# A change to a kernel

A Trainium2 kernel in Tile for eight cores. Each change is traced through the code before it is run; then its result is given, and at the end why.

## The kernel

This version passes the check below. Parts that the changes do not touch are left out, as marked.

~~~python
import contextlib
import numpy as np
import ml_dtypes
from concourse import mybir
import concourse.bass as bass
import concourse.tile as tile
from concourse.replica_groups import get_cc_xor_peer_info
from concourse.kernels.custom_comms.mesh import tile_mesh_allgather_device, tile_mesh_alltoall_device
F32 = mybir.dt.float32
BF = mybir.dt.bfloat16
F16 = mybir.dt.float16
I32 = mybir.dt.int32
AF = mybir.ActivationFunctionType
OP = mybir.AluOpType
AX = mybir.AxisListType
PE = mybir.EngineType.PE
ACT = mybir.EngineType.Activation
NCORES = 8
NB = 4
S = 1024
SEG = 16
L = S // SEG
WU = 32
NCOL = SEG * NB
GR = 8
CC = GR * NCOL
LAG, NIT = 3, 18
H_TOL = 2.0 ** -8
M_TOL = 1.0e-4
BIG = 1.0e30
CLAMP = 1.0e29
DECAY = float(np.exp(np.float32(-0.1)))
GROUPS = [list(range(8))]
ORD = [(0, 0), (1, 1), (1, 0), (0, 2), (1, 2), (2, 0), (0, 1), (0, 3),
       (1, 3), (2, 2), (2, 1), (2, 3), (3, 0), (3, 1), (3, 3), (3, 2)]
LAST = {m: [o for o in ORD if o[0] == m][-1] for m in range(4)}
def input_shard_spec():
    c8 = ("core_a", "core_b", "hbm")
    return {"x": (c8, None, None, None),
            "L1_ffn_weight1": (c8, None, None),
            "L1_ffn_weight2": (c8, None, None)}
def _consts():
# ... lines 43 to 60 left out
    for b in range(NB):
        for sg in range(SEG):
            dmask[b * SEG + sg, sg] = 1.0
            for par in range(2):
                perm[par * 64 + b * SEG + sg, par, b * SEG + sg] = 1.0
            if sg:
                perm[b * SEG + sg - 1, 2, b * SEG + sg] = 1.0
    return g, np.concatenate([m0, m1, m2], axis=1), grow.reshape(128, 256), perm, dmask
def kernel(tc, ins, outs):
    nc = tc.nc
# ... lines 71 to 81 left out
def _col(ap):
    return ap.rearrange("(p o) -> p o", o=1)
def _rowv(ap):
    return ap.rearrange("(o f) -> o f", o=1)
def _body(tc, nc, ins, out, kp, g_t, mask_t, grow_t, id_bf_t, id_h_t, perm_t, dmask_t):
    V, A, G, T = nc.vector, nc.scalar, nc.gpsimd, nc.tensor
    X = kp.tile([128, NB, S], BF, name="X")
    xin = ins["x"].rearrange("b c h w -> b c (h w)")
    for b in range(NB):
        (nc.sync if b % 2 == 0 else nc.scalar).dma_start(out=X[:, b, :], in_=xin[b])
    epsc = kp.tile([128, 1], F32, name="epsc")
    V.memset(epsc[:], 1e-5)
    dum = kp.tile([128, 1], F32, name="dum")
    A.activation(dum[:], epsc[:], AF.Sqrt)
    idb = kp.tile([128, 128], BF, name="idb")
    idh = kp.tile([128, 128], F16, name="idh")
    nc.scalar.dma_start(out=idb[:], in_=id_bf_t[:, :])
    nc.scalar.dma_start(out=idh[:], in_=id_h_t[:, :])
    def colv(name, key=None):
        t = kp.tile([128, 1], F32, name=name + "_c")
        nc.gpsimd.dma_start(out=t[:], in_=_col(ins[key or name]))
        return t
    gamma, beta = colv("L0_conv_gamma"), colv("L0_conv_beta")
    bq, bk = colv("L1_attn_bq"), colv("L1_attn_bk")
    bo_r = kp.tile([1, 128], BF, name="bo_r")
    nc.sync.dma_start(out=bo_r[:], in_=_rowv(ins["L1_attn_bo"]))
    boB = kp.tile([128, 128], F32, name="boB")
    WsB = kp.tile([128, 128], F32, name="WsB")
    wsum = kp.tile([128, 1], F32, name="wsum")
    bs_c = kp.tile([128, 1], F32, name="bs_c")
    perm = kp.tile([128, 3, 128], F32, name="perm")
    nc.sync.dma_start(out=perm[:], in_=perm_t[:, :, :])
    dmask = kp.tile([64, 16], BF, name="dmask")
    nc.sync.dma_start(out=dmask[:], in_=dmask_t[:, :])
    b_in = kp.tile([128, 2], F32, name="b_in")
    nc.gpsimd.dma_start(out=b_in[:], in_=ins["L0_conv_b_in"].rearrange("(m p) -> p m", p=128))
    bh2 = kp.tile([128, 2, 4], F32, name="bh2")
    nc.gpsimd.dma_start(out=bh2[:, 0, :], in_=ins["L0_conv_b_ih"].rearrange("(m p) -> p m", p=128))
    nc.gpsimd.dma_start(out=bh2[:, 1, :], in_=ins["L0_conv_b_hh"].rearrange("(m p) -> p m", p=128))
    bh = kp.tile([128, 4], F32, name="bh")
    ws_r = kp.tile([1, 129], BF, name="ws_r")
    nc.sync.dma_start(out=ws_r[:, 0:128], in_=ins["L1_attn_Ws"].rearrange("p o -> o p"))
    nc.sync.dma_start(out=ws_r[:, 128:129], in_=_col(ins["L1_attn_bs"]))
    bv_c = kp.tile([128, 1], BF, name="bv_c")
    nc.sync.dma_start(out=bv_c[:], in_=_col(ins["L1_attn_bv"]))
    Wq = kp.tile([128, 128], BF, name="Wq")
    Wk = kp.tile([128, 128], BF, name="Wk")
    nc.sync.dma_start(out=Wq[:], in_=ins["L1_attn_Wq"][:, :])
    nc.sync.dma_start(out=Wk[:], in_=ins["L1_attn_Wk"][:, :])
    maskc = kp.tile([128, 640], BF, name="maskc")
    nc.sync.dma_start(out=maskc[:], in_=mask_t[:, :])
    grow0 = kp.tile([128, 8, 32], BF, name="grow0")
    nc.sync.dma_start(out=grow0[:], in_=grow_t[:, :].rearrange("p (n s) -> p n s", s=32))
    bqs = kp.tile([128, 1], F32, name="bqs")
    ones_bf = kp.tile([128, 128], BF, name="ones_bf")
    V.memset(ones_bf[:], 1.0)
    ones_f = kp.tile([128, 1], F32, name="ones_f")
    V.memset(ones_f[:], 1.0)
    e0 = kp.tile([128, 128], BF, name="e0")
    G.memset(e0[:], 0.0)
    G.memset(e0[0:1, :], 1.0)
    bout_p = kp.tile([128, 128], BF, name="bout_p")
    G.memset(bout_p[:], 0.0)
    nc.sync.dma_start(out=bout_p[0:1, :], in_=_rowv(ins["L0_conv_b_out"]))
    WinT = kp.tile([128, 256], BF, name="WinT")
    WihT = kp.tile([128, 2, 512], BF, name="WihT")
    WhhT = kp.tile([128, 4, 512], BF, name="WhhT")
    WoutT = kp.tile([128, 4, 128], BF, name="WoutT")
    gwz = kp.tile([128, 2, 128], BF, name="gwz")
    Wvo = kp.tile([128, 128], F16, name="Wvo")
    bvo = kp.tile([128, 128], BF, name="bvo")
    G.memset(bvo[:], 0.0)
    b1T = kp.tile([128, 4, 8], F32, name="b1T")
    b2T = kp.tile([128, 8], F32, name="b2T")
    Acoef = kp.tile([128, NB], F32, name="Acoef")
    Bcoef = kp.tile([128, NB], F32, name="Bcoef")
    with tc.sbuf_pool(name="hd", bufs=1) as hp, tc.psum_pool(name="hps", bufs=1) as pp:
        Gm = hp.tile([128, 128], F32, name="Gm")
        nc.scalar.dma_start(out=Gm[:], in_=g_t[:, :])
        w_hh = hp.tile([128, 4, 512], BF, name="w_hh")
        nc.scalar.dma_start(out=w_hh[:], in_=ins["L0_conv_w_hh"].rearrange("(m p) k -> p m k", p=128))
        w_ih = hp.tile([128, 4, 256], BF, name="w_ih")
        nc.scalar.dma_start(out=w_ih[:], in_=ins["L0_conv_w_ih"].rearrange("(m p) k -> p m k", p=128))
        w_in = hp.tile([128, 2, 128], BF, name="w_in")
        nc.scalar.dma_start(out=w_in[:], in_=ins["L0_conv_w_in"].rearrange("(m p) k -> p m k", p=128))
        w_out = hp.tile([128, 512], BF, name="w_out")
        nc.scalar.dma_start(out=w_out[:], in_=ins["L0_conv_w_out"][:, :])
        Wv = hp.tile([128, 128], BF, name="Wv")
        nc.scalar.dma_start(out=Wv[:], in_=ins["L1_attn_Wv"][:, :])
        Wo = hp.tile([128, 128], BF, name="Wo")
        nc.scalar.dma_start(out=Wo[:], in_=ins["L1_attn_Wo"][:, :])
        gw = hp.tile([64, 128], BF, name="gw")
        nc.scalar.dma_start(out=gw[:], in_=ins["L1_ffn_gate_w"][:, :])
        b1r = hp.tile([8, 512], BF, name="b1r")
        nc.scalar.dma_start(out=b1r[:], in_=ins["L1_ffn_weight1"][:, 128, :])
        b2r = hp.tile([8, 128], BF, name="b2r")
        nc.scalar.dma_start(out=b2r[:], in_=ins["L1_ffn_weight2"][:, 512, :])
        st = hp.tile([128, NB, 2, 6], F32, name="st")
        mv = hp.tile([128, NB, 2], F32, name="mv")
        q2 = hp.tile([128, NB, 2], F32, name="q2")
        for b in range(NB):
            for hf in range(2):
                V.bn_stats(st[:, b, hf, :], X[:, b, hf * 512:(hf + 1) * 512])
            V.bn_aggr(mv[:, b, :], st[:, b])
        m_, v_ = mv[:, :, 0], mv[:, :, 1]
        V.tensor_copy(q2[:, :, 0], m_)
        V.tensor_tensor(q2[:, :, 1], m_, m_, OP.mult)
        V.tensor_tensor(q2[:, :, 1], q2[:, :, 1], v_, OP.add)
        gps = pp.tile([128, NB, 2], F32, name="gps")
        T.matmul(gps[:].rearrange("p a b -> p (a b)"), lhsT=Gm[:], rhs=q2[:].rearrange("p a b -> p (a b)"), start=True, stop=True)
        gs = hp.tile([128, NB, 2], F32, name="gs")
        V.tensor_copy(gs[:], gps[:])
        tmp = hp.tile([128, NB], F32, name="tmp")
        r = hp.tile([128, NB], F32, name="r")
        V.tensor_tensor(tmp[:], gs[:, :, 0], gs[:, :, 0], OP.mult)
        V.tensor_tensor(tmp[:], gs[:, :, 1], tmp[:], OP.subtract)
        A.activation(r[:], tmp[:], AF.Sqrt, bias=epsc[:])
        V.reciprocal(r[:], r[:])
        dm = hp.tile([128, NB], F32, name="dm")
        V.tensor_tensor(dm[:], m_, gs[:, :, 0], OP.subtract)
        V.tensor_tensor(dm[:], dm[:], r[:], OP.mult)
        e2 = hp.tile([128, NB], F32, name="e2")
        V.tensor_tensor(e2[:], v_, r[:], OP.mult)
        V.tensor_tensor(e2[:], e2[:], r[:], OP.mult)
        t2 = hp.tile([128, NB], F32, name="t2")
        V.tensor_tensor(t2[:], dm[:], dm[:], OP.mult)
        V.tensor_tensor(e2[:], e2[:], t2[:], OP.add)
        mine = hp.tile([128, 2], F32, name="mine")
        every = hp.tile([128, 8, 2], F32, name="every")
        V.tensor_reduce(mine[:, 0:1], dm[:], AX.X, OP.add)
        V.tensor_reduce(mine[:, 1:2], e2[:], AX.X, OP.add)
        with tc.collective(replica_groups=GROUPS, shared_outs=[every[:]], sems=1) as cc:
            (recv,) = cc.sems
            inc = cc.remote_dma_broadcast_einops(every[:], mine[:], remote_sem=recv, repeat="R p f -> S p R f")
            cc.wait_inc(recv, inc, acquire=[every[:]])
        bnst = hp.tile([128, 2], F32, name="bnst")
        V.tensor_reduce(bnst[:], every[:].rearrange("p r f -> p f r"), AX.X, OP.add)
        V.tensor_scalar(bnst[:], bnst[:], 1.0 / 32.0, None, OP.mult)
        bv2 = hp.tile([128, 1], F32, name="bv2")
        V.tensor_tensor(bv2[:], bnst[:, 0:1], bnst[:, 0:1], OP.mult)
        V.tensor_tensor(bv2[:], bnst[:, 1:2], bv2[:], OP.subtract)
        A.activation(bv2[:], bv2[:], AF.Sqrt, bias=epsc[:])
        V.reciprocal(bv2[:], bv2[:])
        V.tensor_tensor(bv2[:], bv2[:], gamma[:], OP.mult)
        V.tensor_scalar(Acoef[:], r[:], bv2[:], None, OP.mult)
        V.tensor_tensor(tmp[:], gs[:, :, 0], Acoef[:], OP.mult)
        c0 = hp.tile([128, 1], F32, name="c0")
        V.tensor_tensor(c0[:], bnst[:, 0:1], bv2[:], OP.mult)
        V.tensor_tensor(c0[:], beta[:], c0[:], OP.subtract)
        V.tensor_scalar(Bcoef[:], tmp[:], -1.0, c0[:], OP.mult, OP.add)
        G.tensor_tensor(bh[:], bh2[:, 0, :], bh2[:, 1, :], OP.add)
        G.tensor_scalar(bqs[:], bq[:], float(-1.0 / np.sqrt(128.0)), None, OP.mult)
        sets = [([w_ih[:, m, k * 128:(k + 1) * 128] for k in range(2) for m in range(4)], [(WihT[:], 0, 8)]),
                ([w_hh[:, m, k * 128:(k + 1) * 128] for k in range(2) for m in range(4)], [(WhhT[:, 0:2, :], 0, 8)]),
                ([w_hh[:, m, k * 128:(k + 1) * 128] for k in range(2, 4) for m in range(4)], [(WhhT[:, 2:4, :], 0, 8)]),
                ([w_in[:, m, :] for m in range(2)] + [w_out[:, k * 128:(k + 1) * 128] for k in range(4)], [(WinT[:], 0, 2), (WoutT[:], 2, 6)])]
        for i, (srcs, dsts) in enumerate(sets):
            pt = pp.tile([128, 8, 128], BF, name=f"ptp{i}")
            for u, src in enumerate(srcs):
                T.transpose(pt[:, u, :], src, idb[:])
            for dst, lo, hi in dsts:
                d = dst if len(dst.shape) == 2 else dst.rearrange("p k m -> p (k m)")
                p_ = pt[:, lo:hi, :].rearrange("p u c -> p (u c)")
                if i % 2:
                    V.tensor_copy(d, p_)
                else:
                    A.activation(d, p_, AF.Copy)
        wsp = pp.tile([128, 129], F32, name="wsp")
        pvo = pp.tile([128, 3, 128], F32, name="pvo")
# ... lines 251 to 254 left out
        V.tensor_copy(bs_c[:], wsp[:, 128:129])
        V.tensor_reduce(wsum[:], WsB[:], AX.X, OP.add)
        wvt = hp.tile([128, 128], BF, name="wvt")
        pt = pp.tile([128, 8, 128], BF, name="ptx")
# ... lines 259 to 273 left out
    NT = NB * 8
    tt = contextlib.ExitStack()
    tp_ = tt.enter_context(tc.sbuf_pool(name="tt", bufs=1))
    TT = tp_.tile([128, NT, 128], F32, name="TT")
# ... lines 278 to 280 left out
    L16 = qp_.tile([128, NB, S], F16, name="L16")
    QT = qp_.tile([128, NB, S], F16, name="QT")
    KT = qp_.tile([128, NB, S], F16, name="KT")
    KG = qp_.tile([128, NB, 32], F16, name="KG")
    LG = qp_.tile([128, NB, 128], F16, name="LG")
    Vt = qp_.tile([128, NT, 128], F16, name="Vt")
    VG = qp_.tile([128, NB, 128], F16, name="VG")
    UT = tp_.tile([128, NB, S], F16, name="UT")
    UK = tp_.tile([128, NT, 128], F16, name="UK")
    W1 = xp_.tile([128, 8, 512], BF, name="W1")
# ... lines 291 to 293 left out
    W2 = xp_.tile([128, 8, 4, 128], BF, name="W2")
    for j in range(4):
        late.append(lambda j=j: nc.sync.dma_start(out=W2[:, :, j, :], in_=ins["L1_ffn_weight2"][:, j * 128:(j + 1) * 128, :].rearrange("e p o -> p e o")))
    ttd = nc.dram_tensor("tt_scratch", [NB * S, 128], F32)
    cm = xp_.tile([128, 32], F32, name="cm")
    cwin = xp_.tile([64, L], F32, name="cwin")
    keeps = [xp_.tile([64, L + 1], F32, name=f"keep{i}") for i in range(2)]
    mem = [xp_.tile([64, L], F32, name=f"mem{i}") for i in range(2)]
    ind = xp_.tile([64, L], BF, name="ind")
    isum = xp_.tile([128, L], BF, name="isum")
    selb = xp_.tile([128, SEG, 128], BF, name="selb")
    late.append(lambda: G.memset(selb[:], 0.0))
    late.append(lambda: G.tensor_copy(selb[0:64], dmask[:].unsqueeze(2).to_broadcast([64, SEG, 128])))
    bad = xp_.tile([128, 4], F32, name="bad")
    flag = xp_.tile([1, 1], I32, name="flag")
    hd = xp_.tile([128, 4, NB, SEG - 1], F32, name="hd")
    sv = xp_.tile([128, 4], F32, name="sv")
    iv = xp_.tile([64, 1], F32, name="iv")
    for k_ in keeps:
        late.append(lambda k_=k_: (G.memset(k_[:], DECAY), G.memset(k_[:, 0:1], 1.0)))
    for z_ in (isum, bad, sv, iv):
        late.append(lambda z_=z_: G.memset(z_[:], 0.0))
    MV = xp_.tile([128, 32, 2], F32, name="MV")
    RS = xp_.tile([128, 32], F32, name="RS")
    NMR = xp_.tile([128, 32], F32, name="NMR")
    CW = xp_.tile([128, 32], F32, name="CW")
    SCALE = float(1.0 / np.sqrt(128.0))
    def seg_view(ap):
        return ap.rearrange("p b t -> p (b t)").rearrange("p (q t) -> p t q", t=L)
    def rsqrt_newton(dst, src, n, pool):
        v = pool.tile([128, n], F32, name=f"nw_v{n}")
        y = pool.tile([128, n], F32, name=f"nw_y{n}")
        a = pool.tile([128, n], F32, name=f"nw_a{n}")
        V.tensor_scalar(v[:], src, 1e-5, None, OP.add)
        V.tensor_single_scalar(y[:].bitcast(I32), v[:].bitcast(I32), 1, OP.logical_shift_right)
        V.tensor_scalar(y[:].bitcast(I32), y[:].bitcast(I32), -1.0, float(0x5F3759DF), OP.mult, OP.add)
        for i in range(2):
            V.tensor_tensor(a[:], y[:], y[:], OP.mult)
            V.scalar_tensor_tensor(a[:], a[:], -0.5, v[:], OP.mult, OP.mult)
            V.scalar_tensor_tensor(dst if i == 1 else y[:], a[:], 1.5, y[:], OP.add, OP.mult)
    def currents(cp):
        V.scalar_tensor_tensor(cm[:], MV[:, :, 0], wsum[:], CW[:], OP.mult, OP.subtract)
        V.tensor_tensor(cm[:], cm[:], RS[:], OP.mult)
        V.tensor_scalar(cm[:], cm[:], -1.0, bs_c[:], OP.mult, OP.add)
        for par in range(2):
            T.matmul(cp[:, :, par], lhsT=perm[:, par, :], rhs=cm[:], start=(par == 0), stop=True, skip_group_check=True)
        V.tensor_copy(cwin[:], cp[0:64].rearrange("p t r -> p (t r)"))
    def carry(pp, ends, m, keep, col):
        sh = pp.tile([128, 1], F32, name="sh")
        V.tensor_tensor(sv[0:64, col:col + 1], m[:, L - 1:L], keep[:, L:L + 1], OP.mult)
        T.matmul(sh[:], lhsT=perm[:, 2, :], rhs=sv[:, col:col + 1], start=True, stop=True)
        ends.append(sh)
        return sh
    def queries_keys(wp, i):
        b, h, qk_ = i // 4, (i // 2) % 2, i % 2
        sl = slice(h * 512, (h + 1) * 512)
        qp = wp.tile([128, 512], F32, name="w")
        T.matmul(qp[:], lhsT=(Wk if qk_ else Wq)[:], rhs=L16[:, b, sl], start=True, stop=True)
        if qk_:
            A.activation(KT[:, b, sl], qp[:], AF.Identity, bias=bk[:])
        else:
            A.activation(QT[:, b, sl], qp[:], AF.Identity, bias=bqs[:], scale=-SCALE)
    def values(wp):
        G.tensor_copy(KG[:, :, 0:16], KT[:, :, 0:S:64])
# ... lines 358 to 360 left out
        for g in range(9):
            vp = wp.tile([128, 512], F32, name="w")
            for u in range(4):
                sl = slice(u * 128, (u + 1) * 128)
                lw = L16[:, g // 2, (g % 2) * 512 + u * 128:(g % 2) * 512 + (u + 1) * 128] if g < 8 else LG[:, u, :]
                T.matmul(vp[:, sl], lhsT=lw, rhs=Wvo[:], start=(u == 0), stop=False, skip_group_check=True)
                T.matmul(vp[:, sl], lhsT=e0[:], rhs=bvo[:], start=False, stop=True, skip_group_check=True)
            dst = Vt[:, g * 4:g * 4 + 4, :] if g < 8 else VG[:]
            A.activation(dst.rearrange("p n c -> p (n c)"), vp[:], AF.Copy)
    NS = WU + L
    with tc.sbuf_pool(name="rn", bufs=1) as rp:
        H = rp.tile([128, 4, L, NCOL], F16, name="H")
        inp = rp.tile([128, 2, L, NCOL], F16, name="inp")
        biasT = rp.tile([128, 4, 512], F32, name="biasT")
        for m in range(4):
            G.tensor_copy(biasT[:, m, :], bh[:, m:m + 1].to_broadcast([128, 512]))
        hz = rp.tile([128, 4, NB, SEG], F16, name="hz")
        late.append(lambda: G.memset(hz[:], 0.0))
        with tc.psum_pool(name="xgp", bufs=1) as xp, tc.psum_pool(name="wps", bufs=1) as wp, \
                tc.psum_pool(name="tpp", bufs=1) as tpp, tc.sbuf_pool(name="cw", bufs=2) as cw, \
                tc.sbuf_pool(name="hwp", bufs=6) as hwp:
            xb = [xp.tile([128, 512], F32, name=f"xb{i}") for i in range(5)]
# ... lines 383 to 394 left out
            zb = wp.tile([128, 2, 128], F32, name="zb")
            ob = wp.tile([128, 4, 128], F32, name="ob")
            order = [(2 * c - WU) % L for c in range(L // 2)]
            def grp_xn(g, eng=G):
                xn = cw.tile([128, GR, NB, SEG], F16, name="xn", bufs=3)
                xv = seg_view(X[:])
                for b in range(NB):
                    eng.tensor_scalar(xn[:, :, b, :], xv[:, g * GR:(g + 1) * GR, b * SEG:(b + 1) * SEG],
                                    Acoef[:, b:b + 1], Bcoef[:, b:b + 1], OP.mult, OP.add)
                xns[g] = xn
            def z_mm(c, k):
                t = order[c]
                T.matmul(zb[:, k, :], lhsT=WinT[:, k * 128:(k + 1) * 128],
                         rhs=xns[t // GR][:, t % GR:t % GR + 2].rearrange("p t b s -> p (t b s)"), start=False, stop=True, skip_group_check=True)
            def z_bias():
                V.tensor_copy(zb[:], b_in[:].unsqueeze(2).to_broadcast([128, 2, 128]))
            def z_act(c):
                t = order[c]
                th = cw.tile([128, 2, 128], F32, name="th")
                A.activation(th[:], zb[:], AF.Tanh)
                V.tensor_tensor(inp[:, :, t:t + 2, :].rearrange("p k t q -> p k (t q)"), zb[:], th[:], OP.subtract)
            def refill(c):
                for m in range(4):
                    bt, _, fresh = bank[(m, c)]
                    if fresh:
                        V.tensor_copy(bt[:], biasT[:, m, :])
            def xg(c, i):
                m, k = (c + 1 + i // 2) % 4, i % 2
                bt, col, _ = bank[(m, c)]
                t = (2 * c - WU) % L
                T.matmul(bt[:, col:col + 2 * NCOL], lhsT=WihT[:, k, m * 128:(m + 1) * 128],
                         rhs=inp[:, k, t:t + 2, :].rearrange("p t q -> p (t q)"), start=False, stop=False, skip_group_check=True)
            ln = {}
            XT = X[:].rearrange("p b (s t) -> p t (b s)", t=L)
            def ln_x(j):
                xp_ = cw.tile([128, 2, NCOL], BF, name="xq", bufs=3)
                G.tensor_copy(xp_[:], XT[:, 2 * j:2 * j + 2, :])
                ln[("x", j)] = xp_
            def ln_mm(j, part):
                o = ob[:, j % 4, :]
                hv = lambda k: H[:, k, 2 * j:2 * j + 2, :].rearrange("p t q -> p (t q)")
                if part == 0:
                    T.matmul(o, lhsT=ln[("x", j)][:].rearrange("p t q -> p (t q)"), rhs=idb[:], start=True, stop=False, skip_group_check=True)
                    T.matmul(o, lhsT=e0[:], rhs=bout_p[:], start=False, stop=False, skip_group_check=True)
                    T.matmul(o, lhsT=hv(0), rhs=WoutT[:, 0, :], start=False, stop=False, skip_group_check=True)
                else:
                    for k in range(1, 4):
                        T.matmul(o, lhsT=hv(k), rhs=WoutT[:, k, :], start=False, stop=(k == 3), skip_group_check=True)
            def ln_cp(j):
                g = j // 4
                if j % 4 == 0:
                    ln[g] = cw.tile([128, 4, 128], F32, name="tq", bufs=3)
                tq = ln[g][:, j % 4, :]
                A.activation(tq, ob[:, j % 4, :], AF.Copy)
                sb = cw.tile([128, 6], F32, name="sb")
                V.bn_stats(sb[:], tq)
                V.bn_aggr(MV[:, j, :], sb[:])
                jk = cw.tile([128, 128], F32, name="jk")
                V.tensor_tensor_reduce(jk[:], tq, WsB[:], 1.0, 0.0, OP.mult, OP.add, CW[:, j:j + 1])
            def ln_l(g):
                sl = slice(g * 4, g * 4 + 4)
                rsqrt_newton(RS[:, sl], MV[:, sl, 1], 4, cw)
                V.scalar_tensor_tensor(NMR[:, sl], MV[:, sl, 0], -1.0, RS[:, sl], OP.mult, OP.mult)
                lt = cw.tile([128, 4, 128], F16, name="lt")
                for u in range(4):
                    i = g * 4 + u
                    if g == 7 and u % 2:
                        A.activation(lt[:, u, :], ln[g][:, u, :], AF.Identity, bias=NMR[:, i:i + 1], scale=RS[:, i:i + 1])
                    else:
                        G.tensor_scalar(lt[:, u, :], ln[g][:, u, :], RS[:, i:i + 1], NMR[:, i:i + 1], OP.mult, OP.add)
                ln[("l", g)] = lt
                G.tensor_tensor(ln[g][:], ln[g][:], boB[:].unsqueeze(1).to_broadcast([128, 4, 128]), OP.add)
                tv = ttd[:, :].rearrange("(q t) c -> q t c", t=L)
                for par in range(2):
                    nc.sync.dma_start(out=tv[:, g * 8 + par:g * 8 + 8:2, :], in_=ln[g][par * 64:par * 64 + 64, :, :])
            def ln_tr(g):
                pt = tpp.tile([128, 4, 128], F16, name="pt")
                for u in range(4):
                    T.transpose(pt[:, u, :], ln[("l", g)][:, u, :], idh[:])
                dst, src = seg_view(L16[:])[:, g * 8:g * 8 + 8, :], pt[:].rearrange("p u (r q) -> p (u r) q", r=2)
                if g == 7:
                    A.activation(dst, src, AF.Copy)
                else:
                    V.tensor_copy(dst, src)
            def ln_work(t):
                j = (t - 2) // 2
                if t >= 0 and t % 2 == 0 and t // 2 < 32:
                    ln_x(t // 2)
                if t >= L and j < 32:
                    ln_mm(j, t % 2)
                if t >= 4 and t % 2 == 0 and j - 1 < 32:
                    ln_cp(j - 1)
                if t >= 11 and (t - 11) % 8 == 0 and (t - 11) // 8 < 8:
                    ln_l((t - 11) // 8)
                if t >= 16 and t % 8 == 0 and t // 8 - 2 < 8:
                    ln_tr(t // 8 - 2)
            with tc.manual_schedule(engines={PE, ACT}):
                gorder = [(((L - WU) // GR) + j) % 8 for j in range(8)]
                grp_xn(gorder[0], V)
                grp_xn(gorder[1])
                for x in xb + [zb]:
                    xf = x[:] if len(x.shape) == 2 else x[:].rearrange("p k t -> p (k t)")
                    T.matmul(xf, lhsT=idh[:], rhs=idh[:, 0:1].to_broadcast(list(xf.shape)), start=True, stop=False, skip_group_check=True)
                for c in range(2):
# ... lines 499 to 504 left out
                for i in range(8):
                    xg(0, i)
                hprev = None
                for n in range(NS):
                    t = n - WU
                    c = n // 2
                    hw = hwp.tile([128, 4, NCOL], F16, name="hw") if t < -1 else None
                    for (m, k) in ORD:
# ... lines 513 to 517 left out
                        if LAST[m] == (m, k):
                            if t == -1:
                                A.activation(hz[:, m, :, 1:], ps.rearrange("p (b s) -> p b s", s=SEG)[:, :, 0:SEG - 1], AF.Tanh)
                            elif t < 0:
                                A.activation(hw[:, m, :], ps, AF.Tanh)
                            else:
                                A.activation(H[:, m, t, :], ps, AF.Tanh)
                    if t < -1:
                        hprev = (lambda hw: lambda k: hw[:, k, :])(hw)
                    elif t == -1:
                        hprev = lambda k: hz[:, k].rearrange("p b s -> p (b s)")
                    else:
                        hprev = (lambda t: lambda k: H[:, k, t, :])(t)
                    if n >= 3 and late:
# ... lines 532 to 547 left out
                for t in range(L, L + 9):
                    ln_work(t)
                    if t == L + 1:
                        V.tensor_tensor(hd[:], hz[:, :, :, 1:], H[:, :, L - 1, :].rearrange("p k (b s) -> p k b s", s=SEG)[:, :, :, 0:SEG - 1], OP.subtract)
                        V.tensor_tensor(hd[:], hd[:], hd[:], OP.mult)
                        V.tensor_reduce(bad[:, 1:2], hd[:].rearrange("p k b s -> p (k b s)"), AX.X, OP.max)
                        V.tensor_scalar(bad[:, 0:1], bad[:, 1:2], H_TOL * H_TOL, None, OP.is_gt)
                    if t == L + 3:
                        currents(wp.tile([128, 32, 2], F32, name="zb"))
        XT = X[:].rearrange("p b (s t) -> p t (b s)", t=L)
        def sequential():
            with tc.psum_pool(name="sps", bufs=2) as wp, tc.psum_pool(name="spp", bufs=1) as pp, tc.sbuf_pool(name="ss", bufs=2) as ss:
                with tc.For_i(0, SEG - 1):
                    V.tensor_copy(hz[:, :, :, 1:], H[:, :, L - 1, :].rearrange("p k (b s) -> p k b s", s=SEG)[:, :, :, 0:SEG - 1])
                    for t in range(L):
                        for m in range(4):
                            ps = wp.tile([128, 512], F32, name="w")
# ... lines 565 to 567 left out
                            for k in range(4):
                                hp = H[:, k, t - 1, :] if t else hz[:, k].rearrange("p b s -> p (b s)")
                                T.matmul(ps[:, 0:NCOL], lhsT=WhhT[:, k, ms], rhs=hp, start=False, stop=(k == 3))
                            A.activation(H[:, m, t, :], ps[:, 0:NCOL], AF.Tanh, bias=bh[:, m:m + 1])
                tv = ttd[:, :].rearrange("(q t) c -> q t c", t=L)
                for j in range(32):
                    xq = ss.tile([128, 2, NCOL], BF, name="xq")
                    V.tensor_copy(xq[:], XT[:, 2 * j:2 * j + 2, :])
                    o = wp.tile([128, 512], F32, name="w")
# ... lines 577 to 580 left out
                    tq = ss.tile([128, 128], F32, name="tq")
                    V.tensor_copy(tq[:], o[:, 0:128])
                    sb = ss.tile([128, 6], F32, name="sb")
                    V.bn_stats(sb[:], tq[:])
                    V.bn_aggr(MV[:, j, :], sb[:])
                    jk = ss.tile([128, 128], F32, name="jk")
                    V.tensor_tensor_reduce(jk[:], tq[:], WsB[:], 1.0, 0.0, OP.mult, OP.add, CW[:, j:j + 1])
                    rsqrt_newton(RS[:, j:j + 1], MV[:, j, 1:2], 1, ss)
                    V.scalar_tensor_tensor(NMR[:, j:j + 1], MV[:, j, 0:1], -1.0, RS[:, j:j + 1], OP.mult, OP.mult)
                    lt = ss.tile([128, 128], F16, name="lt")
                    V.tensor_scalar(lt[:], tq[:], RS[:, j:j + 1], NMR[:, j:j + 1], OP.mult, OP.add)
                    V.tensor_tensor(tq[:], tq[:], boB[:], OP.add)
                    for par in range(2):
                        nc.sync.dma_start(out=tv[:, 2 * j + par, :], in_=tq[par * 64:par * 64 + 64, :])
                    pt = pp.tile([128, 128], F16, name="pt")
                    T.transpose(pt[:], lt[:], idh[:])
# ... lines 597 to 599 left out
                currents(pp.tile([128, 32, 2], F32, name="cp"))
                V.memset(iv[:], 0.0)
                m = mem[(NIT - 1) % 2]
                with tc.For_i(0, SEG):
                    V.memset(keeps[0][:, 1:], DECAY)
                    with tc.For_i(0, L + 1):
# ... lines 606 to 609 left out
        with tc.psum_pool(name="qps", bufs=4) as wp, tc.psum_pool(name="pps", bufs=3) as pp, tc.psum_pool(name="ppn", bufs=1) as pn:
            with tc.block(), tc.manual_schedule(engines={PE, ACT, mybir.EngineType.DVE}):
                tc.mark_branch_hint_location("redo", "LikelyTaken", engines=(PE, mybir.EngineType.DVE))
                ends = [iv] * LAG
                for it in range(NIT):
                    k0, k1 = keeps[it % 2], keeps[(it + 1) % 2]
                    m = mem[it % 2]
                    V.tensor_tensor_scan(m[:], k0[:, 0:L], cwin[:], ends[it][0:64, :], OP.mult, OP.add)
                    if it:
                        carry(pp, ends, mem[(it - 1) % 2], k0, it % 2)
                    V.tensor_scalar(k1[:, 1:], m[:], 1.0, DECAY, OP.is_lt, OP.mult)
                    if it >= 2:
                        queries_keys(wp, it - 2)
                sh = carry(pp, ends, m, k1, 0)
                V.tensor_tensor(k0[:, 1:], k0[:, 1:], k1[:, 1:], OP.subtract)
                V.tensor_copy(sv[0:64, 2:3], ends[NIT - 1][0:64, :])
                V.tensor_tensor(sv[0:64, 2:3], sv[0:64, 2:3], sh[0:64, :], OP.subtract)
                V.tensor_reduce(sv[0:64, 3:4], k0[:, 1:], AX.X, OP.max, apply_absolute_value=True)
                V.tensor_reduce(sv[0:64, 3:4], sv[0:64, 2:4], AX.X, OP.max, apply_absolute_value=True)
                V.tensor_scalar(bad[0:64, 2:3], sv[0:64, 3:4], M_TOL, None, OP.is_gt)
                nb = pn.tile([1, 1], F32, name="nb")
                T.matmul(nb[:], lhsT=bad[:, 0:1], rhs=ones_f[:], start=True, stop=False)
                T.matmul(nb[:], lhsT=bad[:, 2:3], rhs=ones_f[:], start=False, stop=True)
                V.tensor_copy(flag[:], nb[:])
                for i in range(NIT - 2, 16):
                    queries_keys(wp, i)
        fl = nc.values_load(flag[0:1, 0:1], min_val=0, max_val=256)
        with tc.If(fl > 0, label="redo", preferred_fallthrough_block=False):
            sequential()
    V.tensor_scalar(ind[:], mem[(NIT - 1) % 2][:], 1.0, None, OP.is_ge)
    indall = xp_.tile([64, 8, L], BF, name="indall")
    with tc.collective(replica_groups=GROUPS, shared_outs=[indall[:]], sems=1) as cc:
        (recv,) = cc.sems
        inc = cc.remote_dma_broadcast_einops(indall[:], ind[:], remote_sem=recv, repeat="R p f -> S p R f")
        cc.wait_inc(recv, inc, acquire=[indall[:]])
    for b in range(NB):
        nc.sync.dma_start(out=TT[:, b * 8:(b + 1) * 8, :], in_=ttd[b * S:(b + 1) * S, :].rearrange("(n p) c -> p n c", p=128))
    if True:
        with tc.psum_pool(name="tps", bufs=3) as wp, tc.psum_pool(name="tpt", bufs=2) as wt, tc.psum_pool(name="tpo", bufs=2) as wo, \
                tc.psum_pool(name="tpu", bufs=1) as wu, tc.sbuf_pool(name="aw", bufs=6) as aw, tc.sbuf_pool(name="an", bufs=2) as an, \
                tc.sbuf_pool(name="a1", bufs=1) as a1:
            NP_ = 6
            pr = [a1.tile([128, 384], F16, name=f"pr{i}") for i in range(NP_)]
# ... lines 653 to 655 left out
            with nc.allow_low_precision("counts up to 8"):
                V.tensor_reduce(isum[0:64, :], indall[:].rearrange("p r t -> p t r"), AX.X, OP.add)
            brow = a1.tile([128, S], BF, name="brow")
            for hf in range(2):
                cp = wp.tile([128, 512], F32, name="w")
# ... lines 661 to 663 left out
            Mg = a1.tile([128, 8, 32], BF, name="Mg")
# ... lines 665 to 668 left out
            for n in range(8):
                m_n = a1.tile([128, 288], BF, name=f"Mn{n}")
                Mn.append(m_n)
                e_ = V if n < 2 else G
                if n == 0:
                    V.tensor_tensor(m_n[:, 128:256], maskc[:, 0:128], brow[:, 0:128], OP.add)
                else:
                    mo = 128 if n == 1 else 384
                    e_.tensor_tensor(m_n[:, 0:256], maskc[:, mo:mo + 256], brow[:, (n - 1) * 128:(n + 1) * 128], OP.add)
                e_.tensor_copy(m_n[:, 256:288], Mg[:, n, :])
            ops, lss = {}, {}
            def attend(n):
                c0 = 128 if n == 0 else 0
                nk = 1 if n == 0 else 2
                nsl = slice(n * 128, (n + 1) * 128)
                ls = lss[n] = an.tile([128, NB], F32, name="ls")
                op = ops[n] = wo.tile([128, NB, 128], F32, name="wo")
                for b in range(NB):
                    i = b * 8 + n
                    qt = QT[:, b, nsl]
                    sp = wp.tile([128, 512], F32, name="w")
                    T.matmul(sp[:, c0:256], lhsT=qt, rhs=KT[:, b, (n + 1 - nk) * 128:(n + 1) * 128], start=True, stop=False, skip_group_check=True)
                    T.matmul(sp[:, 256:288], lhsT=qt, rhs=KG[:, b, :], start=False, stop=True, skip_group_check=True)
                    sc = aw.tile([128, 288], F32, name="sc")
                    ml = aw.tile([128, 1], F32, name="ml")
                    V.tensor_tensor_reduce(sc[:, c0:], sp[:, c0:288], Mn[n][:, c0:], 1.0, CLAMP, OP.add, OP.min, ml[:])
                    p = pr[(n * NB + b) % NP_]
                    A.activation(p[:, c0:288], sc[:, c0:], AF.Exp, bias=ml[:], scale=-1.0, accum_out=ls[:, b:b + 1])
                    ptp = wt.tile([128, 3, 128], F16, name="wt")
                    for j in range(2 - nk, 3):
                        T.transpose(ptp[:, j, :], p[:, j * 128:(j + 1) * 128], idh[:])
                    pt = aw.tile([128, 3, 128], F16, name="pt")
                    A.activation(pt[:, 2 - nk:, :], ptp[:, 2 - nk:, :], AF.Copy)
                    for j in range(2 - nk, 3):
                        rv = Vt[:, i + j - 1, :] if j < 2 else VG[:, b, :]
                        T.matmul(op[:, b, :], lhsT=pt[:, j, :], rhs=rv, start=(b == 0 and j == 2 - nk), stop=(j == 2), skip_group_check=True)
            def residual(n, mv):
                ls, op = lss.pop(n), ops.pop(n)
                rl = an.tile([128, NB], F32, name="rl")
                V.tensor_scalar(rl[:], ls[:], 1e-30, None, OP.max)
                V.reciprocal(rl[:], rl[:])
                for b in range(NB):
                    V.scalar_tensor_tensor(TT[:, b * 8 + n, :], op[:, b, :], rl[:, b:b + 1], TT[:, b * 8 + n, :], OP.mult, OP.add)
                    sb = aw.tile([128, 6], F32, name="sb")
                    V.bn_stats(sb[:], TT[:, b * 8 + n, :])
                    V.bn_aggr(mv[:, b, :], sb[:])
            def normed(ns, mv):
                k = NB * len(ns)
                r2 = an.tile([128, k], F32, name=f"r2_{k}")
                n2 = an.tile([128, k], F32, name=f"n2_{k}")
                rsqrt_newton(r2[:], mv[:, 0:k, 1], k, an)
                V.scalar_tensor_tensor(n2[:], mv[:, 0:k, 0], -1.0, r2[:], OP.mult, OP.mult)
                for h, n in enumerate(ns):
                    tu = wu.tile([128, NB, 128], F16, name="tu")
                    for b in range(NB):
                        i, q = b * 8 + n, h * NB + b
                        if n == 7:
                            V.tensor_scalar(UK[:, i, :], TT[:, i, :], r2[:, q:q + 1], n2[:, q:q + 1], OP.mult, OP.add)
                        elif n == 6 and b % 2:
                            A.activation(UK[:, i, :], TT[:, i, :], AF.Identity, bias=n2[:, q:q + 1], scale=r2[:, q:q + 1])
                        else:
                            G.tensor_scalar(UK[:, i, :], TT[:, i, :], r2[:, q:q + 1], n2[:, q:q + 1], OP.mult, OP.add)
                        T.transpose(tu[:, b, :], UK[:, i, :], idh[:])
                    A.activation(UT[:, :, n * 128:(n + 1) * 128], tu[:], AF.Copy)
            groups = [[0, 1], [2, 3], [4, 5], [6], [7]]
            g = 0
            for n in range(9):
                if n < 8:
                    attend(n)
                if n:
                    if groups[g][0] == n - 1:
                        mv = an.tile([128, 2 * NB, 2], F32, name="mv")
                    residual(n - 1, mv[:, (n - 1 - groups[g][0]) * NB:, :])
                    if groups[g][-1] == n - 1:
                        normed(groups[g], mv)
                        g += 1
        qk.close()
        with tc.sbuf_pool(name="f1", bufs=1) as f1, tc.sbuf_pool(name="fw", bufs=2) as fw:
            E = [f1.tile([128, S], F32, name=f"E{p}") for p in range(2)]
            Sel = [f1.tile([128, S], F16, name=f"Sel{p}") for p in range(2)]
            SelT = [f1.tile([128, 8, 128], F16, name=f"SelT{p}") for p in range(2)]
            rs = [f1.tile([128, 1], F32, name=f"rs{p}") for p in range(2)]
            with tc.psum_pool(name="fpl", bufs=1) as plp:
                pl = plp.tile([128, NB, 64], F32, name="pl")
                with tc.psum_pool(name="fps", bufs=3) as wp, tc.psum_pool(name="lgp", bufs=2) as lgp:
                    lgs, m8s, nms, Rs, sms = [], [], [], [], []
                    for p in range(2):
                        lg = lgp.tile([128, S], F32, name="lg")
# ... lines 757 to 761 left out
                        m8s.append(fw.tile([128, 8], F32, name="m8"))
                        nms.append(fw.tile([128, 1], F32, name="nm"))
                        sms.append(fw.tile([128, 1], F32, name="sm"))
                        Rs.append(fw.tile([128, S], F32, name="R"))
                    def top(p):
                        V.max(m8s[p][:], lgs[p][:])
                        V.tensor_scalar(nms[p][:], m8s[p][:, 0:1], -1.0, None, OP.mult)
                        A.activation(E[p][:], lgs[p][:], AF.Exp, bias=nms[p][:], accum_out=sms[p][:])
                        V.match_replace(Rs[p][:], m8s[p][:], lgs[p][:], -1.0e30)
                    def select(p):
                        V.reciprocal(rs[p][:], sms[p][:])
                        V.scalar_tensor_tensor(Sel[p][:], Rs[p][:], -1.0e30, E[p][:], OP.is_le, OP.mult)
                        dg = fw.tile([128, 128], F16, name="dg")
                        G.tensor_scalar(dg[:], idh[:], rs[p][:], None, OP.mult)
                        for h in range(2):
                            sp = wp.tile([128, 512], F32, name="w")
                            for n in range(4):
                                T.matmul(sp[:, n * 128:(n + 1) * 128], lhsT=Sel[p][:, (h * 4 + n) * 128:(h * 4 + n + 1) * 128], rhs=dg[:],
                                         start=(n == 0), stop=True, skip_group_check=True)
                            A.activation(SelT[p][:, h * 4:(h + 1) * 4, :], sp[:].rearrange("p (n e) -> p n e", e=128), AF.Copy)
                    def pool_tokens(p):
                        for b in (2 * p, 2 * p + 1):
                            for n in range(8):
                                T.matmul(pl[:, b, :], lhsT=UK[:, b * 8 + n, :], rhs=SelT[p][:, n, (b % 2) * 64:(b % 2) * 64 + 64],
                                         start=(b == 0 and n == 0), stop=(n == 7), skip_group_check=True)
# ... lines 787 to 796 left out
                PL = f1.tile([128, 8, 8, NB], F16, name="PL")
                V.tensor_copy(PL[:].rearrange("p o e b -> p b (o e)"), pl[:])
            with tc.psum_pool(name="mps", bufs=1) as mp_:
                PX = xp_.tile([128, 8, 32], F16, name="PX")
                tile_mesh_alltoall_device(tc, PX[:], PL[:].rearrange("p o e b -> p o (e b)"), replica_groups=GROUPS)
                PXv = PX[:].rearrange("p r (e b) -> p r e b", b=NB)
                HG = f1.tile([128, 4, 8, 32], F16, name="HG")
                hp = mp_.tile([128, 4, 8, 32], F32, name="hp")
# ... lines 805 to 808 left out
                hb = f1.tile([128, 4, 8, 32], F32, name="hb")
# ... lines 810 to 812 left out
                op = mp_.tile([128, 8, 32], F32, name="op")
# ... lines 814 to 817 left out
                OE = f1.tile([128, 8, 8, NB], F16, name="OE")
                V.tensor_tensor(OE[:].rearrange("p r e b -> p e r b"), op[:].rearrange("p e (r b) -> p e r b", b=NB),
                                b2T[:].unsqueeze(2).unsqueeze(3).to_broadcast([128, 8, 8, NB]), OP.add)
                OX = xp_.tile([128, 8, 32], F16, name="OX")
                tile_mesh_alltoall_device(tc, OX[:], OE[:].rearrange("p r e b -> p r (e b)"), replica_groups=GROUPS)
            with tc.psum_pool(name="cps", bufs=3) as wp, tc.psum_pool(name="cpt", bufs=2) as wt2:
                OT = f1.tile([128, NB, 64], F16, name="OT")
                V.tensor_copy(OT[:], OX[:].rearrange("p o (e b) -> p b (o e)", b=NB))
                OZ = f1.tile([128, NB, 128], F16, name="OZ")
                G.memset(OZ[:], 0.0)
                FO = f1.tile([128, NB, S], BF, name="FO")
                GA = f1.tile([128, 8, NB, S], BF, name="GA")
                def combine(b, h):
                    p, bb = b // 2, b % 2
                    if bb == 0 and h == 0:
                        tpx = wt2.tile([128, 128], F16, name="wt")
# ... lines 834 to 837 left out
                    fp = wp.tile([128, 512], F32, name="w")
# ... lines 839 to 842 left out
                    y = fw.tile([128, 4, 128], BF, name="y", bufs=3)
                    i0 = b * 8 + h * 4
                    V.tensor_tensor(y[:], fp[:].rearrange("p (n c) -> p n c", c=128), TT[:, i0:i0 + 4, :], OP.add)
                    yt = wp.tile([128, 4, 128], BF, name="yt")
# ... lines 847 to 851 left out
                with tc.collective(replica_groups=GROUPS, shared_outs=[GA[:]], sems=len(parts)) as cc:
# ... lines 853 to 855 left out
                    for arm in tc.SwitchCoreId([mybir.EngineType.Pool, mybir.EngineType.SP]):
# ... lines 857 to 859 left out
                        for (b, h, sl), sem in zip(parts, cc.sems):
# ... lines 861 to 864 left out
                            else:
                                n = sum(bin(get_cc_xor_peer_info(arm.logical + q, q, node_id_4=arm.node_id_4).peer_dma_mask).count("1")
                                        for q in range(1, NCORES))
                                cc.wait_inc(sem, n, acquire=[GA[:, :, b, sl]])
                                nc.sync.dma_start(out=o[b, :, 1:8, sl], in_=GA[:, 1:8, b, sl])
    tt.close()
~~~

## The check

Each version is built for the chip and then run in the instruction-level simulator with its race detector on. The run must end, and the outputs must be finite and agree with the reference within bounds. A version can fail by a data race, a semaphore race, a deadlock, NaN or inf, wrong values, a read of memory that it has not written, or a refusal by the build. The simulator fills memory that was never written with NaN and refuses most reads of bytes that still belong to an earlier tile. Tile gives a tile its slot at its first write; tiles of one tag take their slots in the order in which the code first writes them, while other ready work may be reordered; a deadlock over slots is found when the kernel is built.

## Change 1, to the kernel above

~~~diff
--- before.py
+++ after.py
@@ -92,7 +92,7 @@
     epsc = kp.tile([128, 1], F32, name="epsc")
     V.memset(epsc[:], 1e-5)
     dum = kp.tile([128, 1], F32, name="dum")
-    A.activation(dum[:], epsc[:], AF.Sqrt)
+    A.activation(dum[:], epsc[:], AF.Tanh)
     idb = kp.tile([128, 128], BF, name="idb")
     idh = kp.tile([128, 128], F16, name="idh")
     nc.scalar.dma_start(out=idb[:], in_=id_bf_t[:, :])
@@ -195,8 +195,7 @@
         r = hp.tile([128, NB], F32, name="r")
         V.tensor_tensor(tmp[:], gs[:, :, 0], gs[:, :, 0], OP.mult)
         V.tensor_tensor(tmp[:], gs[:, :, 1], tmp[:], OP.subtract)
-        A.activation(r[:], tmp[:], AF.Sqrt, bias=epsc[:])
-        V.reciprocal(r[:], r[:])
+        G.tensor_scalar(r[:], tmp[:], 1e-5, -0.5, OP.add, OP.pow)
         dm = hp.tile([128, NB], F32, name="dm")
         V.tensor_tensor(dm[:], m_, gs[:, :, 0], OP.subtract)
         V.tensor_tensor(dm[:], dm[:], r[:], OP.mult)
@@ -220,8 +219,7 @@
         bv2 = hp.tile([128, 1], F32, name="bv2")
         V.tensor_tensor(bv2[:], bnst[:, 0:1], bnst[:, 0:1], OP.mult)
         V.tensor_tensor(bv2[:], bnst[:, 1:2], bv2[:], OP.subtract)
-        A.activation(bv2[:], bv2[:], AF.Sqrt, bias=epsc[:])
-        V.reciprocal(bv2[:], bv2[:])
+        G.tensor_scalar(bv2[:], bv2[:], 1e-5, -0.5, OP.add, OP.pow)
         V.tensor_tensor(bv2[:], bv2[:], gamma[:], OP.mult)
         V.tensor_scalar(Acoef[:], r[:], bv2[:], None, OP.mult)
         V.tensor_tensor(tmp[:], gs[:, :, 0], Acoef[:], OP.mult)
@@ -320,17 +318,8 @@
     SCALE = float(1.0 / np.sqrt(128.0))
     def seg_view(ap):
         return ap.rearrange("p b t -> p (b t)").rearrange("p (q t) -> p t q", t=L)
-    def rsqrt_newton(dst, src, n, pool):
-        v = pool.tile([128, n], F32, name=f"nw_v{n}")
-        y = pool.tile([128, n], F32, name=f"nw_y{n}")
-        a = pool.tile([128, n], F32, name=f"nw_a{n}")
-        V.tensor_scalar(v[:], src, 1e-5, None, OP.add)
-        V.tensor_single_scalar(y[:].bitcast(I32), v[:].bitcast(I32), 1, OP.logical_shift_right)
-        V.tensor_scalar(y[:].bitcast(I32), y[:].bitcast(I32), -1.0, float(0x5F3759DF), OP.mult, OP.add)
-        for i in range(2):
-            V.tensor_tensor(a[:], y[:], y[:], OP.mult)
-            V.scalar_tensor_tensor(a[:], a[:], -0.5, v[:], OP.mult, OP.mult)
-            V.scalar_tensor_tensor(dst if i == 1 else y[:], a[:], 1.5, y[:], OP.add, OP.mult)
+    def rsqrt(dst, src):
+        G.tensor_scalar(dst, src, 1e-5, -0.5, OP.add, OP.pow)
     def currents(cp):
         V.scalar_tensor_tensor(cm[:], MV[:, :, 0], wsum[:], CW[:], OP.mult, OP.subtract)
         V.tensor_tensor(cm[:], cm[:], RS[:], OP.mult)
@@ -430,8 +419,10 @@
                 xp_ = cw.tile([128, 2, NCOL], BF, name="xq", bufs=3)
                 G.tensor_copy(xp_[:], XT[:, 2 * j:2 * j + 2, :])
                 ln[("x", j)] = xp_
+            def out_of(j):
+                return xb[spare][:, 0:128] if j == 31 else ob[:, j % 4, :]
             def ln_mm(j, part):
-                o = ob[:, j % 4, :]
+                o = out_of(j)
                 hv = lambda k: H[:, k, 2 * j:2 * j + 2, :].rearrange("p t q -> p (t q)")
                 if part == 0:
                     T.matmul(o, lhsT=ln[("x", j)][:].rearrange("p t q -> p (t q)"), rhs=idb[:], start=True, stop=False, skip_group_check=True)
@@ -445,7 +436,7 @@
                 if j % 4 == 0:
                     ln[g] = cw.tile([128, 4, 128], F32, name="tq", bufs=3)
                 tq = ln[g][:, j % 4, :]
-                A.activation(tq, ob[:, j % 4, :], AF.Copy)
+                A.activation(tq, out_of(j), AF.Copy)
                 sb = cw.tile([128, 6], F32, name="sb")
                 V.bn_stats(sb[:], tq)
                 V.bn_aggr(MV[:, j, :], sb[:])
@@ -453,7 +444,7 @@
                 V.tensor_tensor_reduce(jk[:], tq, WsB[:], 1.0, 0.0, OP.mult, OP.add, CW[:, j:j + 1])
             def ln_l(g):
                 sl = slice(g * 4, g * 4 + 4)
-                rsqrt_newton(RS[:, sl], MV[:, sl, 1], 4, cw)
+                rsqrt(RS[:, sl], MV[:, sl, 1])
                 V.scalar_tensor_tensor(NMR[:, sl], MV[:, sl, 0], -1.0, RS[:, sl], OP.mult, OP.mult)
                 lt = cw.tile([128, 4, 128], F16, name="lt")
                 for u in range(4):
@@ -472,7 +463,7 @@
                 for u in range(4):
                     T.transpose(pt[:, u, :], ln[("l", g)][:, u, :], idh[:])
                 dst, src = seg_view(L16[:])[:, g * 8:g * 8 + 8, :], pt[:].rearrange("p u (r q) -> p (u r) q", r=2)
-                if g == 7:
+                if g >= 6:
                     A.activation(dst, src, AF.Copy)
                 else:
                     V.tensor_copy(dst, src)
@@ -548,10 +539,7 @@
                 for t in range(L, L + 9):
                     ln_work(t)
                     if t == L + 1:
-                        V.tensor_tensor(hd[:], hz[:, :, :, 1:], H[:, :, L - 1, :].rearrange("p k (b s) -> p k b s", s=SEG)[:, :, :, 0:SEG - 1], OP.subtract)
-                        V.tensor_tensor(hd[:], hd[:], hd[:], OP.mult)
-                        V.tensor_reduce(bad[:, 1:2], hd[:].rearrange("p k b s -> p (k b s)"), AX.X, OP.max)
-                        V.tensor_scalar(bad[:, 0:1], bad[:, 1:2], H_TOL * H_TOL, None, OP.is_gt)
+                        G.tensor_tensor(hd[:], hz[:, :, :, 1:], H[:, :, L - 1, :].rearrange("p k (b s) -> p k b s", s=SEG)[:, :, :, 0:SEG - 1], OP.subtract)
                     if t == L + 3:
                         currents(wp.tile([128, 32, 2], F32, name="zb"))
         XT = X[:].rearrange("p b (s t) -> p t (b s)", t=L)
@@ -585,7 +573,7 @@
                     V.bn_aggr(MV[:, j, :], sb[:])
                     jk = ss.tile([128, 128], F32, name="jk")
                     V.tensor_tensor_reduce(jk[:], tq[:], WsB[:], 1.0, 0.0, OP.mult, OP.add, CW[:, j:j + 1])
-                    rsqrt_newton(RS[:, j:j + 1], MV[:, j, 1:2], 1, ss)
+                    rsqrt(RS[:, j:j + 1], MV[:, j, 1:2])
                     V.scalar_tensor_tensor(NMR[:, j:j + 1], MV[:, j, 0:1], -1.0, RS[:, j:j + 1], OP.mult, OP.mult)
                     lt = ss.tile([128, 128], F16, name="lt")
                     V.tensor_scalar(lt[:], tq[:], RS[:, j:j + 1], NMR[:, j:j + 1], OP.mult, OP.add)
@@ -620,6 +608,10 @@
                     V.tensor_scalar(k1[:, 1:], m[:], 1.0, DECAY, OP.is_lt, OP.mult)
                     if it >= 2:
                         queries_keys(wp, it - 2)
+                    if it == 8:
+                        V.tensor_reduce(bad[:, 1:2], hd[:].rearrange("p k b s -> p (k b s)"), AX.X, OP.max, apply_absolute_value=True)
+                    if it == 9:
+                        V.tensor_scalar(bad[:, 0:1], bad[:, 1:2], H_TOL, None, OP.is_gt)
                 sh = carry(pp, ends, m, k1, 0)
                 V.tensor_tensor(k0[:, 1:], k0[:, 1:], k1[:, 1:], OP.subtract)
                 V.tensor_copy(sv[0:64, 2:3], ends[NIT - 1][0:64, :])
@@ -705,8 +697,7 @@
             def residual(n, mv):
                 ls, op = lss.pop(n), ops.pop(n)
                 rl = an.tile([128, NB], F32, name="rl")
-                V.tensor_scalar(rl[:], ls[:], 1e-30, None, OP.max)
-                V.reciprocal(rl[:], rl[:])
+                G.tensor_scalar(rl[:], ls[:], 1e-30, -1.0, OP.max, OP.pow)
                 for b in range(NB):
                     V.scalar_tensor_tensor(TT[:, b * 8 + n, :], op[:, b, :], rl[:, b:b + 1], TT[:, b * 8 + n, :], OP.mult, OP.add)
                     sb = aw.tile([128, 6], F32, name="sb")
@@ -716,7 +707,7 @@
                 k = NB * len(ns)
                 r2 = an.tile([128, k], F32, name=f"r2_{k}")
                 n2 = an.tile([128, k], F32, name=f"n2_{k}")
-                rsqrt_newton(r2[:], mv[:, 0:k, 1], k, an)
+                rsqrt(r2[:], mv[:, 0:k, 1])
                 V.scalar_tensor_tensor(n2[:], mv[:, 0:k, 0], -1.0, r2[:], OP.mult, OP.mult)
                 for h, n in enumerate(ns):
                     tu = wu.tile([128, NB, 128], F16, name="tu")
@@ -730,7 +721,7 @@
                             G.tensor_scalar(UK[:, i, :], TT[:, i, :], r2[:, q:q + 1], n2[:, q:q + 1], OP.mult, OP.add)
                         T.transpose(tu[:, b, :], UK[:, i, :], idh[:])
                     A.activation(UT[:, :, n * 128:(n + 1) * 128], tu[:], AF.Copy)
-            groups = [[0, 1], [2, 3], [4, 5], [6], [7]]
+            groups = [[n] for n in range(8)]
             g = 0
             for n in range(9):
                 if n < 8:
~~~

### Trace

1. Hunks in order.
 a. `dum` uses Tanh in place of Sqrt; reads `epsc`.
 b. `r` from `tmp` by one GpSimd add/pow; the ScalarE Sqrt and the VectorE reciprocal go.
 c. `bv2` likewise, in place.
 d. `rsqrt_newton` becomes `rsqrt(dst, src)` on GpSimd; tags `nw_v*`, `nw_y*`, `nw_a*` vanish.
 e. `out_of(j)`: j == 31 goes to `xb[spare][:, 0:128]`; used in `ln_mm` and `ln_cp`.
 f. `ln_l` calls `rsqrt(RS[:, sl], MV[:, sl, 1])`.
 g. `ln_tr` evacuates g = 6 on ScalarE too.
 h. `hd` is a GpSimd subtract; square, max and compare leave t == L + 1.
 i. `sequential` calls `rsqrt` with one column.
 j. Max of |hd| at it == 8 and compare at it == 9, into `bad`.
 k. `rl` by GpSimd max/pow.
 l. `normed` calls `rsqrt`; `groups` becomes eight singletons.

2. Hunk a. `V.memset(epsc[:], 1e-5)` stands before the Tanh, so the read is of written bytes. No printed line reads `dum`. The table loads are placed by the build before activations that need them; the value of `dum` has no consumer. Closed.

3. Hunks b and c: is any operand in PSUM? `tmp`, `r`, `bv2` are `hp` tiles from an `sbuf_pool`; `gs` is the SBUF copy of `gps`. GpSimd has no PSUM port, and none is asked for. Arithmetic: (tmp + 1e-5)^-0.5 equals 1/sqrt(tmp + eps), eps formerly coming as `bias=epsc[:]`. `tmp` is E[x²] − mean², nonnegative up to rounding far below the eps for ordinary data, so the base stays positive. For `bv2`, out equals in element for element. Each Q7 core works its own partitions, so in-place is harmless. The next reader, `V.tensor_tensor(dm[:], dm[:], r[:], OP.mult)`, is on VectorE; the read-after-write on the `r` tile gets a semaphore from tile tracking. Whether GpSimd accepts `OP.pow` is not stated by the Trainium skill; add and mult are used there already. A small build risk stays open and no printed line refuses it.

4. Hunks d, f, i, l, operands. `MV`, `RS` are `xp_` SBUF tiles; `mv`, `r2` come from `an`, SBUF. All F32. Shapes: `RS[:, g*4:g*4+4]` is [128, 4], `MV[:, sl, 1]` is [128, 4] with step 2, equal. In `sequential`, [128, 1] against [128, 1]. In `normed`, `r2` is [128, k] and `mv[:, 0:k, 1]` is [128, k]. Are any callers of the old name left? Printed calls were three: `ln_l`, `sequential`, `normed`; all three are changed. Precision: the two-step Newton result is replaced by a direct power, which does not worsen `RS`, hence nor the threshold comparison through `cm`.

5. Writer before reader in `ln_l(g)`. `MV[:, j, :]` is written by `V.bn_aggr` in `ln_cp(j)`. ln_cp(j) runs at t = 2j + 4. g = 0 needs j = 3, at t = 10; ln_l(0) is at t = 11. g = 6 needs j = 27, t = 58; ln_l(6) at t = 59. g = 7 needs j = 31, t = 66; ln_l(7) at t = 67. Every write is traced before the read. `NMR` follows `RS` across engines by tile dependency.

6. Hunk e. When does j = 31 come up? `ln_mm(j, t % 2)` with j = (t − 2)//2 gives 31 at t = 64 and 65, both in `for t in range(L, L + 9)`, after the recurrence's last step t = 63. `ln_cp(31)` is at t = 66. Does part 0's `start=True` wipe a live accumulation? It clears has_written bits over the whole 2 KiB bank of `xb[spare]`. The last recurrence group in any `xb` bank was consumed by `A.activation(H[:, m, t, :], ps, AF.Tanh)` at t = 63, issued earlier; a later write to the same tile waits on that read. Further, `hv(k)` for j = 31 reads H at t = 62, 63. Thus nothing in the five banks is live whichever index `spare` has.

7. Where is `spare` bound? Lines 383 to 394 are left out and build `bank`; the diff adds no binding. Five banks serve four m values, so a spare index is natural there, but it is not printed. No verdict can rest on it. The shape: `xb[i]` is [128, 512] F32, [:, 0:128] is [128, 128], the shape of `ob[:, 3, :]`. The group at j = 31: start=True with `idb`, then `e0`, k = 0, then k = 1..3 with stop at 3, all to one address; the read at t = 66 comes after it. `ob` keeps slots 0 to 2 for j = 28 to 30. Starting the new group in another bank also leaves `ln_cp(30)`, read at t = 64, free of conflict: two live tiles never share a bank.

8. Lifetime of the `xb` bank: pool `xgp` stays open to the end of the `with` that also contains `currents(wp.tile(..., name="zb"))` at t = 67. That tile takes the old `zb` slot, not `xb`. No stale-owner read.

9. Hunk g: can the in-order ScalarE queue close a cycle? ln_tr(6) is at t = 64, ln_tr(7) at t = 72, `pt` has one slot. ScalarE at t = 64: copy for ln_cp(30), then the L16 copy for g = 6. It waits for PE transposes, which wait for `lt(6)`, written on GpSimd from RS and NMR of j ≤ 27, whose ScalarE copies were issued by t = 58. All sources are earlier in ScalarE order. At t = 66 `ln_cp(31)` waits for PE's part 1 at t = 65, after the g = 6 transposes in PE order; those need only earlier ScalarE work. No cycle. For g = 7, `pt` needs the g = 6 copy, at t = 64, before t = 72.

10. Slots of `lt` (default 2) and `tq` (3): `lt(7)`, first written at t = 67, needs `lt(5)` freed by ln_tr(5) at t = 56. `tq(7)`, first written by ln_cp(28) at t = 60, needs `tq(4)` freed by its scratch DMA from ln_l(4) at t = 43. Satisfied without later work.

11. Hunk h. The GpSimd subtract reads `hz[:, :, :, 1:]` and `H` at L − 1, both SBUF F16, and writes `hd` [128, 4, 4, 15] F32; the engine has three free dims, as before. Writers: Tanh at t == −1 and t = 63, before t = 65. Who else changes `hz` or `H`? The `late` memset of `hz`, ahead of the Tanh at t == −1, and `sequential`, after the block; WAR on the tiles orders the latter.

12. Hunk j. At it = 0, 1, 8, 9, 17: it = 8 reduces |hd| into `bad[:, 1:2]`, it = 9 compares into `bad[:, 0:1]`, and after it = 17 the `nb` matmul reads `bad[:, 0:1]`. VectorE is in program order in this block and compare follows reduce with waits given on the column. Could `hd` be unwritten? Its only writer is traced outside and before `tc.block()`. `bad` columns beyond were zeroed by `late`, so rows 64 to 127 of column 2 stay 0. The test |d| > H_TOL equals d² > H_TOL² for finite d. The flag keeps its meaning.

13. Hunk k. `ls` is an `an` SBUF tile filled by `accum_out=ls[:, b:b + 1]` for all four b. max with 1e-30, power −1 gives at most 1e30, finite F32. `rl` feeds VectorE as pointer scalar.

14. Hunk l, loop. n = 0: attend only. n = 1: groups[0] = [0], mv allocated, slice (0 − 0)·4 = 0, residual(0), normed([0]), g = 1. n = 4: groups[3] = [3], offset 0. n = 8: residual(7), normed([7]), g = 8, loop ends with no further index. `mv` is [128, 8, 2]; residual writes rows 0..3, normed reads 0:4: no unwritten row. The tags become `r2_4`, `n2_4`, two slots; `q = b`. `tu` has one slot, freed by the UT copy before the next group. UK for 7 on VectorE, 6 partly ScalarE unchanged. Waits between attend(n) and residual(n − 1) on `wo` and `ls`, two slots each, are as traced: allocation n + 1 needs residual(n − 1), already written.

15. Weighing. Space falls. No certain fault appears. The riskiest new access is `xb[spare][:, 0:128]` with a bank-wide start; the t = 63 Tanh into `H`, ahead of t = 64, closes its data side. Remaining doubt is the unseen binding of `spare` and GpSimd's `pow`. The forecast is a pass.

Verdict before the run: it passes the check (chance of passing: 86 in 100).

### Result

The version was refused by the build.

~~~text
AssertionError: tensor_scalar on nc.gpsimd: op0=add and op1=pow must each be one of bypass, add, subtract, mult, max, min, is_equal, is_gt, is_ge, is_le, is_lt, the Pool engine's TENSOR_SCALAR op set (neuron-cc: NCC_IXCG966 "Instruction engine check failed (Pool)"; a bit-vector op pair is a Vector-engine-only form there, NCC_IBIR766). not_equal and the bit-vector ops run on nc.vector.tensor_scalar; divide, pow, mod and abs_max on neither engine's tensor_scalar
~~~

## Why change 1 failed

Another version passed the same check. Against the failing version (the hunks that bear on the fault; 5 others are left out):

~~~diff
--- before.py
+++ after.py
@@ -195,7 +195,8 @@
         r = hp.tile([128, NB], F32, name="r")
         V.tensor_tensor(tmp[:], gs[:, :, 0], gs[:, :, 0], OP.mult)
         V.tensor_tensor(tmp[:], gs[:, :, 1], tmp[:], OP.subtract)
-        G.tensor_scalar(r[:], tmp[:], 1e-5, -0.5, OP.add, OP.pow)
+        A.activation(r[:], tmp[:], AF.Sqrt, bias=epsc[:])
+        V.reciprocal(r[:], r[:])
         dm = hp.tile([128, NB], F32, name="dm")
         V.tensor_tensor(dm[:], m_, gs[:, :, 0], OP.subtract)
         V.tensor_tensor(dm[:], dm[:], r[:], OP.mult)
@@ -219,7 +220,8 @@
         bv2 = hp.tile([128, 1], F32, name="bv2")
         V.tensor_tensor(bv2[:], bnst[:, 0:1], bnst[:, 0:1], OP.mult)
         V.tensor_tensor(bv2[:], bnst[:, 1:2], bv2[:], OP.subtract)
-        G.tensor_scalar(bv2[:], bv2[:], 1e-5, -0.5, OP.add, OP.pow)
+        A.activation(bv2[:], bv2[:], AF.Sqrt, bias=epsc[:])
+        V.reciprocal(bv2[:], bv2[:])
         V.tensor_tensor(bv2[:], bv2[:], gamma[:], OP.mult)
         V.tensor_scalar(Acoef[:], r[:], bv2[:], None, OP.mult)
         V.tensor_tensor(tmp[:], gs[:, :, 0], Acoef[:], OP.mult)
@@ -318,8 +320,23 @@
     SCALE = float(1.0 / np.sqrt(128.0))
     def seg_view(ap):
         return ap.rearrange("p b t -> p (b t)").rearrange("p (q t) -> p t q", t=L)
-    def rsqrt(dst, src):
-        G.tensor_scalar(dst, src, 1e-5, -0.5, OP.add, OP.pow)
+    def rsqrt(dst, src, n, pool, E=None):
+        E = E or V
+        v = pool.tile([128, n], F32, name=f"nw_v{n}")
+        y = pool.tile([128, n], F32, name=f"nw_y{n}")
+        a = pool.tile([128, n], F32, name=f"nw_a{n}")
+        V.tensor_scalar(v[:], src, 1e-5, None, OP.add)
+        V.tensor_single_scalar(y[:].bitcast(I32), v[:].bitcast(I32), 1, OP.logical_shift_right)
+        V.tensor_scalar(y[:].bitcast(I32), y[:].bitcast(I32), -1.0, float(0x5F3759DF), OP.mult, OP.add)
+        for i in range(2):
+            E.tensor_tensor(a[:], y[:], y[:], OP.mult)
+            if E is V:
+                V.scalar_tensor_tensor(a[:], a[:], -0.5, v[:], OP.mult, OP.mult)
+                V.scalar_tensor_tensor(dst if i == 1 else y[:], a[:], 1.5, y[:], OP.add, OP.mult)
+            else:
+                E.tensor_tensor(a[:], a[:], v[:], OP.mult)
+                E.tensor_scalar(a[:], a[:], -0.5, 1.5, OP.mult, OP.add)
+                E.tensor_tensor(dst if i == 1 else y[:], a[:], y[:], OP.mult)
     def currents(cp):
         V.scalar_tensor_tensor(cm[:], MV[:, :, 0], wsum[:], CW[:], OP.mult, OP.subtract)
         V.tensor_tensor(cm[:], cm[:], RS[:], OP.mult)
@@ -697,7 +714,8 @@
             def residual(n, mv):
                 ls, op = lss.pop(n), ops.pop(n)
                 rl = an.tile([128, NB], F32, name="rl")
-                G.tensor_scalar(rl[:], ls[:], 1e-30, -1.0, OP.max, OP.pow)
+                V.tensor_scalar(rl[:], ls[:], 1e-30, None, OP.max)
+                V.reciprocal(rl[:], rl[:])
                 for b in range(NB):
                     V.scalar_tensor_tensor(TT[:, b * 8 + n, :], op[:, b, :], rl[:, b:b + 1], TT[:, b * 8 + n, :], OP.mult, OP.add)
                     sb = aw.tile([128, 6], F32, name="sb")
~~~

The deciding rule comes from the message: on `nc.gpsimd`, both ops of a `tensor_scalar` must belong to a fixed set (bypass, add, subtract, mult, max, min and five comparisons), and `pow` is on neither engine's `tensor_scalar`.

The pair add and pow stands in three changed lines: `G.tensor_scalar(r[:], tmp[:], 1e-5, -0.5, OP.add, OP.pow)`, the same form on `bv2`, and the body of `rsqrt(dst, src)`. The message does not name the operand. The first met in program order is likely the one on `r`. The line `G.tensor_scalar(rl[:], ls[:], 1e-30, -1.0, OP.max, OP.pow)` breaks the same rule with max and pow; that it would be refused in its turn was not run. Operand memory, shapes and dtypes play no part.

The repair removes every pow. The first two hunks shown restore `AF.Sqrt` with `bias=epsc[:]` followed by `V.reciprocal`. The third rebuilds the Newton form: the shift stays on `V`, and the optional GpSimd branch uses only `tensor_tensor` with mult and a `tensor_scalar` with mult and add, both in the permitted set. The fourth restores `OP.max` with no second op, then `V.reciprocal`. This is a cure: the same quantities are computed with instructions that the build accepts, and no check is silenced.

On a chip. The build refuses this version, so no program exists and nothing reaches a chip.

The trace in hindsight. Step 3 went wrong. It asked whether GpSimd takes `OP.pow`, noted that add and mult were used there already, and left "a small build risk". That add and mult are accepted says nothing about pow.

Steps 4 and 13 then counted on the power as available: step 4 checked only memory, shape, callers and precision of `rsqrt`, and step 13 worked out the range of the max/pow result without asking whether its second op exists. Step 15 ranked `xb[spare]` as the riskiest access, above an unverified op in four places.

The kernel gave a strong hint, though no proof: its printed lines nowhere use pow. It spends a bitcast, a shift and two Newton rounds on an inverse square root, and writes `OP.max` and `V.reciprocal` as two instructions, although one add/pow or max/pow would replace them. The timings recounted in steps 5, 9 and 10 hold (ln_cp(31) at t = 66, ln_l(7) at t = 67, ln_tr(7) at t = 72).

To carry over. When a change brings an ALU op the kernel has never used into a `tensor_scalar`, check that op against the op set of that instruction on that engine before tracing data and order. A passing kernel that takes several instructions around the op is a reason to doubt it is available.
